# A change to a kernel

A Trainium2 kernel in raw Bass. Each change is traced through the code before it is run; then its result is given, and at the end why.

## The inputs

From the reference program:

~~~python
kernel_name = 'mk_lm_tower_d1_tok_ids256_r4_c7116a'
~~~

The reference program's inputs, by name, type and shape:

~~~text
x: int32 [64, 128]
L0_tok_emb_table: float32 [1024, 64]
L0_tok_Wq: float32 [64, 64]
L0_tok_bq: float32 [64]
L0_tok_Wk: float32 [64, 64]
L0_tok_bk: float32 [64]
L0_tok_Wv: float32 [64, 64]
L0_tok_bv: float32 [64]
L0_attn_W_qkv: float32 [64, 192]
L0_attn_b_qkv: float32 [192]
L0_attn_W_out: float32 [64, 64]
L0_attn_b_out: float32 [64]
L0_ffn_gate_w: float32 [64, 16]
L0_ffn_gate_b: float32 [16]
L0_ffn_w1: float32 [16, 64, 128]
L0_ffn_b1: float32 [16, 128]
L0_ffn_w2: float32 [16, 128, 64]
L0_ffn_b2: float32 [16, 64]
L0_ffn_gamma: float32 [64]
L0_ffn_beta: float32 [64]
~~~

## The kernel

This version passes the check below. Parts that the changes do not touch are left out, as marked.

~~~python
from contextlib import ExitStack
import concourse.bass as bass
from concourse import mybir
F32 = mybir.dt.float32
F32R = mybir.dt.float32r
I32 = mybir.dt.int32
U32 = mybir.dt.uint32
ACT = mybir.ActivationFunctionType
ALU = mybir.AluOpType
AX = mybir.AxisListType
P = 128
CHUNK = 4
PAIRS = CHUNK // 2
SLOTS = 8
Z_BANKS = 3
RING = 4
PARTS = 4
LN_EPS = 1e-5
SUM_EPS = 1e-7
NORM_EPS = 1e-12
class Chunk:
    def __init__(self, number, half, parity):
        self.number, self.half, self.parity = number, half, parity
    def at(self, per_chunk, n):
        return self.number * per_chunk + n
    def before(self, per_chunk, n=None):
        if isinstance(self.number, int) and self.number == 0:
            return None
        return (self.number - 1) * per_chunk + (per_chunk if n is None else n)
class Step:
    def __init__(self, k, chunks, m=None):
        def chunk(off):
            n = k + off
            if m is not None:
                return Chunk(2 * m + n, m + n // 2, n % 2)
            return Chunk(n, n // 2, n % 2) if 0 <= n < chunks else None
        self.old, self.moe, self.gate, self.linear, self.attend, self.fetch = (chunk(o) for o in range(-1, 5))
        self.at = {"old": self.old, "moe": self.moe, "gate": self.gate, "linear": self.linear,
                   "attend": self.attend, "fetch": self.fetch}
def steps(engine, chunks, body):
    first, last = 2, (chunks - 4) // 2 * 2
    for k in range(-4, first):
        body(Step(k, chunks))
    with engine.Fori(first // 2, last // 2) as m:
        body(Step(0, chunks, m))
        body(Step(1, chunks, m))
    for k in range(last, chunks + 1):
        body(Step(k, chunks))
def wait(engine, semaphore, value):
    if value is not None:
        engine.wait_ge(semaphore, value)
def build(nc, x, emb, Wq, bq, Wk, bk, Wv, bv, W_qkv, b_qkv, W_out, b_out,
          gate_w, gate_b, w1, b1, w2, b2, gamma, beta, out):
    SEQS, T = x.shape
    VOCAB, C = emb.shape
    E, _, F = w1.shape
    CHUNKS = SEQS // CHUNK
    TOK = CHUNK * T
    VT = VOCAB // P
    GW = 200
    assert T == P and F == P and C == 64 and E == 2 * SLOTS and CHUNKS % 2 == 0
    SCORE_SCALE = float(C) ** -0.5
    KV_SCALE = float(T) ** -0.5
    SMALL = 16 * 12
    N_CONST = 13
    gates_dram = [nc.dram_tensor(f"gates{i}", (E, TOK), F32, kind="Internal").ap() for i in range(2)]
    table = nc.dram_tensor("qkv_table", (VOCAB, 3 * C), F32, kind="Internal").ap()
    with ExitStack() as ctx:
        def sb(name, shape, dt=F32):
            return ctx.enter_context(nc.sbuf_tensor(name, shape, dt))
        def ps(name):
            return ctx.enter_context(nc.psum_tensor(name, [P, 512], F32))
        def sem(name):
            return ctx.enter_context(nc.semaphore(name))
        bank_a, bank_b, bank_c, bank_d, bank_acc = (ps(n) for n in ("bank_a", "bank_b", "bank_c", "bank_d", "bank_acc"))
        bank_z = [ps(f"bank_z{i}") for i in range(Z_BANKS)]
        ident = sb("ident", [P, P])
        ident2 = sb("ident2", [P, C])
        iota = sb("iota", [P, E])
        iota_i = sb("iota_i", [P, E], I32)
        ident2_r = sb("ident2_r", [P, C], F32R)
        ones = sb("ones", [P, 1])
        minus_half = sb("minus_half", [P, CHUNK])
        tok_w = sb("tok_w", [C + 1, 3 * C])
        qkv_w = sb("qkv_w", [C + 1, 3 * C])
        wout = sb("wout", [C, C])
        wv_t = sb("wv_t", [C, C + 1])
        qk_mean = sb("qk_mean", [C + 1, 2])
        gate_s = sb("gate_s", [P, E])
        gate_bias = sb("gate_bias", [P, E])
        w1_raw = sb("w1_raw", [P, E * F])
        w1_hi = sb("w1_hi", [P, E * F], F32R)
        w1_lo = sb("w1_lo", [P, E * F], F32R)
        w2_s = sb("w2_s", [P, E, C])
        b1_s = sb("b1_s", [E, F])
        b1_neg = sb("b1_neg", [P, E])
        b1_diag = sb("b1_diag", [P, E, E])
        b2_s = sb("b2_s", [E, C])
        gate_const = sb("gate_const", [E, C])
# ... lines 100 to 102 left out
        emb_s = sb("emb_s", [P, VT, C])
        emb_t = sb("emb_t", [C + 1, VOCAB])
        table_s = sb("table_s", [P, VT, 3 * C])
# ... lines 106 to 129 left out
        q2n_t = sb("q2n_t", [P, PAIRS, P])
        k_max = sb("k_max", [P, PAIRS])
        k_rn = sb("k_rn", [P, PAIRS])
        kv = sb("kv", [P, PAIRS, C])
        h2 = [sb(f"h2{i}", [P, CHUNK, C]) for i in range(2)]
        h2b = [sb(f"h2b{i}", [P, CHUNK, C]) for i in range(2)]
        x3 = sb("x3", [P, CHUNK, C])
        x3_parts = sb("x3_parts", [P, CHUNK, 2, C])
        x3_t = [sb(f"x3_t{i}", [P, TOK], F32R) for i in range(2)]
        logits = sb("logits", [P, CHUNK, E])
        top = sb("top", [P, CHUNK, 8])
        top_at = sb("top_at", [P, CHUNK, 8], U32)
        gap = sb("gap", [P, CHUNK])
        gap_exp = sb("gap_exp", [P, CHUNK])
        gap_sum = sb("gap_sum", [P, CHUNK])
        top_w = sb("top_w", [P, CHUNK, 2])
        chosen = sb("chosen", [P, CHUNK, 2, E])
        weighed = sb("weighed", [P, CHUNK, 2, E])
        gates = sb("gates", [P, CHUNK, E])
# ... lines 149 to 163 left out
        emb_in = sem("emb_in")
        tokw_in = sem("tokw_in")
        small_in = sem("small_in")
# ... lines 167 to 173 left out
        table_mm = sem("table_mm")
        table_ev = sem("table_ev")
        table_out = sem("table_out")
        centred = sem("centred")
        split = sem("split")
        b_turned = sem("b_turned")
        b1_set = sem("b1_set")
        fused = sem("fused")
# ... lines 182 to 219 left out
        gate_step = sem("gate_step")
# ... lines 221 to 226 left out
        x3_low = sem("x3_low")
        pool_gate = sem("pool_gate")
        h2b_done = sem("h2b_done")
        yg_done = sem("yg_done")
        res_done = sem("res_done")
        gathered = [sem(f"gathered{i}") for i in range(2)]
        gates_out = [sem(f"gates_out{i}") for i in range(2)]
        spread_in = [[sem(f"spread_in{i}_{n}") for n in range(PARTS)] for i in range(2)]
        stored = sem("stored")
        N_Q, N_K, N_LN, N_GATE = 4, 2, 4, 6 + 2 * CHUNK
        def fixed(engine):
            engine.nop(nofuse=True)
        block = ctx.enter_context(nc.Block())
        @block.sync
        def _(sp):
            sp.dma_start(x_s[:], x).then_inc(x_in, 16)
            sp.dma_start(emb_s[:], emb.rearrange("(t p) c -> p t c", p=P)).then_inc(emb_in, 16)
            for i, (w, b) in enumerate(((Wq, bq), (Wk, bk), (Wv, bv))):
                sp.dma_start(tok_w[0:C, i * C:(i + 1) * C], w).then_inc(tokw_in, 16)
                sp.dma_start(tok_w[C:C + 1, i * C:(i + 1) * C], b.rearrange("(a c) -> a c", a=1)).then_inc(tokw_in, 16)
            sp.dma_start(qkv_w[0:C, :], W_qkv).then_inc(small_in, 16)
            sp.dma_start(qkv_w[C:C + 1, :], b_qkv.rearrange("(a c) -> a c", a=1)).then_inc(small_in, 16)
            sp.dma_start(wout[:], W_out).then_inc(small_in, 16)
            sp.dma_start(out_bias[:], b_out.partition_broadcast(P)).then_inc(small_in, 16)
            sp.dma_start(b1_s[:], b1).then_inc(small_in, 16)
            sp.dma_start(b2_s[:], b2).then_inc(small_in, 16)
            sp.dma_start(w2_s[:], w2.rearrange("e f c -> f e c")).then_inc(small_in, 16)
            for half in range(2):
                sp.dma_start(gate_s[half * C:(half + 1) * C, :], gate_w).then_inc(small_in, 16)
                sp.dma_start(w1_raw[half * C:(half + 1) * C, :].rearrange("c (e f) -> c e f", e=E),
                             w1.rearrange("e c f -> c e f")).then_inc(w1_in, 16)
            sp.dma_start(gate_bias[:], gate_b.partition_broadcast(P)).then_inc(small_in, 16)
            sp.dma_start(gamma_s[:], gamma.partition_broadcast(P)).then_inc(small_in, 16)
            sp.dma_start(beta_s[:], beta.partition_broadcast(P)).then_inc(small_in, 16)
            sp.wait_ge(table_ev, VT)
            sp.dma_start(table.rearrange("(t p) c -> p t c", p=P), table_s[:]).then_inc(table_out, 16)
            def body(st):
                if st.gate:
                    c = st.gate
                    sp.wait_ge(gates_copied, c.at(1, 1))
                    fixed(sp)
                    if not (isinstance(c.number, int) and c.number < 2):
                        sp.wait_ge(hidden_ready, (c.number - 1) * E)
                    sp.dma_start(gates_dram[c.parity], gates_t[c.parity][:]).then_inc(gates_out[c.parity], 16)
                    sp.wait_ge(gates_out[c.parity], 16 * (c.half + 1))
                    n = E // PARTS
                    for i in range(PARTS):
                        rows = gates_dram[c.parity][i * n:(i + 1) * n, :].rearrange("e t -> (e t)")
                        sp.dma_start(spread[c.parity][:, i * n * TOK:(i + 1) * n * TOK], rows.partition_broadcast(P))\
                          .then_inc(spread_in[c.parity][i], 16)
                if st.old:
                    c = st.old
                    sp.wait_ge(res_done, c.at(1, 1))
                    fixed(sp)
                    rows = out[bass.ds(c.number * CHUNK, CHUNK), :, :].rearrange("s t c -> t s c")
                    sp.dma_start(rows, res[:]).then_inc(stored, 16)
            steps(sp, CHUNKS, body)
            sp.wait_ge(stored, 16 * CHUNKS)
        @block.gpsimd
        def _(pool):
# ... lines 287 to 295 left out
            pool.wait_ge(const_set, 6)
            nc.gpsimd.affine_select(out=ident2[:], in_=ident2[:], compare_op=ALU.not_equal, fill=1.0, base=-C,
                                    pattern=[[-1, C]], channel_multiplier=1).then_inc(const_set, 1)
            nc.gpsimd.tensor_copy(iota[:], iota_i[:]).then_inc(const_set, 1)
            nc.gpsimd.memset(ones[:], 1.0).then_inc(const_set, 1)
            nc.gpsimd.memset(b1_diag[:], 0.0).then_inc(const_set, 1)
            nc.gpsimd.memset(x1[:, :, C:C + 1], 1.0).then_inc(const_set, 1)
            nc.gpsimd.memset(gath[0][:, :, 3 * C:3 * C + 1], 1.0).then_inc(const_set, 1)
            nc.gpsimd.memset(gath[1][:, :, 3 * C:3 * C + 1], 1.0).then_inc(const_set, 1)
            pool.wait_ge(small_in, SMALL)
            pool.wait_ge(table_out, 16)
            pool.wait_ge(tok_set, 1)
            def gather(c, first, last):
                if first == 0:
                    if not (isinstance(c.number, int) and c.number < 2):
                        pool.wait_ge(pv_done, c.number - 1)
                        pool.wait_ge(gathered[c.parity], 16 * CHUNK * c.half)
                    nc.gpsimd.tensor_copy(rows_now[c.parity][:], tok_id[:, bass.ds(c.number * CHUNK, CHUNK)])\
                      .then_inc(rows_set, 1)
                    pool.wait_ge(rows_set, c.at(1, 1))
                    fixed(pool)
                for s in range(first, last):
                    nc.gpsimd.indirect_dma_start(
                        gath[c.parity][:, s, 0:3 * C], None, table,
                        bass.IndirectOffsetOnAxis(ap=rows_now[c.parity][:, s:s + 1], axis=0),
                    ).then_inc(gathered[c.parity], 16)
            def ln_factors(i, c):
                pool.wait_ge(ln_stat[i], c.at(2 * CHUNK, 2 * CHUNK))
                fixed(pool)
                nc.gpsimd.tensor_scalar(var[i][:], mv[i][:, :, 1], LN_EPS, None, ALU.add).then_inc(ln_pool[i], 1)
                nc.gpsimd.tensor_scalar(neg_mean[i][:], mv[i][:, :, 0], -1.0, None, ALU.mult).then_inc(ln_pool[i], 1)
                pool.wait_ge(ln_pool[i], c.at(N_LN, 1))
                nc.gpsimd.tensor_tensor(rstd[i][:], var[i][:], minus_half[:], ALU.pow).then_inc(ln_pool[i], 1)
                pool.wait_ge(ln_pool[i], c.at(N_LN, 3))
                nc.gpsimd.tensor_tensor(shift[i][:], neg_mean[i][:], rstd[i][:], ALU.mult).then_inc(ln_pool[i], 1)
            def low_parts(c):
                pool.wait_ge(x3_high, c.at(1, 1))
                wait(pool, x3_turned, c.before(1))
                nc.gpsimd.tensor_tensor(x3_parts[:, :, 1, :], x3[:], x3_parts[:, :, 0, :], ALU.subtract)\
                  .then_inc(x3_low, 1)
            def q_factors(c):
                pool.wait_ge(q4_done, c.at(CHUNK, CHUNK))
                fixed(pool)
                nc.gpsimd.tensor_scalar(q4_max[:], q4_sum[:], NORM_EPS ** 2, None, ALU.max).then_inc(q_pool, 1)
                pool.wait_ge(q_pool, c.at(3, 1))
                nc.gpsimd.tensor_tensor(q_rn[:], q4_max[:], minus_half[:], ALU.pow).then_inc(q_pool, 1)
                pool.wait_ge(q_pool, c.at(3, 2))
                wait(pool, q2n_done, c.before(CHUNK))
                nc.gpsimd.tensor_tensor(q_scale[:], q_rn[:], sq_rec[:, 0:CHUNK], ALU.mult).then_inc(q_pool, 1)
            def k_factors(c):
                pool.wait_ge(k_step, c.at(N_K, 1))
                nc.gpsimd.tensor_tensor(k_rn[:], k_max[:], minus_half[:, 0:PAIRS], ALU.pow).then_inc(k_pool, 1)
            def add_out_bias(c):
                pool.wait_ge(h1_step, c.at(2, 2))
                if not (isinstance(c.number, int) and c.number < 2):
                    pool.wait_ge(h2_done, 2 * (c.number - 1))
                nc.gpsimd.tensor_tensor(h1b[c.parity][:], h1[:], out_bias[:].unsqueeze(1).to_broadcast([P, CHUNK, C]),
                                        ALU.add).then_inc(h1b_done, 1)
            def add_beta(c):
                pool.wait_ge(h2_done, c.at(2, 2))
                if not (isinstance(c.number, int) and c.number < 2):
                    pool.wait_ge(res_done, c.number - 1)
                nc.gpsimd.tensor_tensor(h2b[c.parity][:], h2[c.parity][:],
                                        beta_s[:].unsqueeze(1).to_broadcast([P, CHUNK, C]),
                                        ALU.add).then_inc(h2b_done, 1)
            def make_gates(c):
                pool.wait_ge(gate_step, c.at(N_GATE, N_GATE))
                nc.gpsimd.tensor_tensor(weighed[:], chosen[:], top_w[:].unsqueeze(3).to_broadcast([P, CHUNK, 2, E]),
                                        ALU.mult).then_inc(pool_gate, 1)
                pool.wait_ge(pool_gate, c.at(2, 1))
                wait(pool, gates_turned, c.before(1))
                nc.gpsimd.tensor_tensor(gates[:], weighed[:, :, 0, :], weighed[:, :, 1, :], ALU.add)\
                  .then_inc(pool_gate, 1)
            def result(c):
                pool.wait_ge(yn_done, c.at(CHUNK, CHUNK))
                nc.gpsimd.tensor_tensor(yg[:], yn[:], gamma_s[:].unsqueeze(1).to_broadcast([P, CHUNK, C]),
                                        ALU.mult).then_inc(yg_done, 1)
                pool.wait_ge(yg_done, c.at(1, 1))
                wait(pool, stored, c.before(16))
                nc.gpsimd.tensor_tensor(res[:], yg[:], h2b[c.parity][:], ALU.add).then_inc(res_done, 1)
            def body(st):
                if st.gate:
                    low_parts(st.gate)
                if st.fetch:
                    gather(st.fetch, 0, 3)
                if st.linear:
                    q_factors(st.linear)
                if st.moe:
                    add_beta(st.moe)
                if st.linear:
                    k_factors(st.linear)
                if st.attend:
                    add_out_bias(st.attend)
                if st.fetch:
                    gather(st.fetch, 3, 4)
                if st.gate:
                    make_gates(st.gate)
                if st.attend:
                    ln_factors(0, st.attend)
                if st.old:
                    ln_factors(2, st.old)
                if st.linear:
                    ln_factors(1, st.linear)
                if st.old:
                    result(st.old)
            steps(pool, CHUNKS, body)
        @block.scalar
        def _(act):
            for t in range(VT):
                act.wait_ge(table_mm, t + 1)
                nc.scalar.copy(table_s[:, t, :], (bank_b if t % 2 == 0 else bank_c)[:, 0:3 * C]).then_inc(table_ev, 1)
            def normalise(i, c, dst, src, done):
                act.wait_ge(ln_pool[i], c.at(N_LN, N_LN))
                for s in range(CHUNK):
                    nc.scalar.activation(dst[:, s, :], src[:, s, :], ACT.Identity, bias=shift[i][:, s:s + 1],
                                         scale=rstd[i][:, s:s + 1]).then_inc(done, 1)
            def copy_acc(c):
                act.wait_ge(hidden_used, c.at(E, E))
                wait(act, acc_turned, c.before(1))
                nc.scalar.copy(acc[:], bank_acc[:]).then_inc(acc_copied, 1)
            def copy_qk(c):
                act.wait_ge(qk_turned, c.at(1, 1))
                wait(act, scored, c.before(1))
                for i in range(2):
                    nc.scalar.copy(qk_t[:, i, :], bank_a[i * C:(i + 1) * C, :]).then_inc(qk_copied, 1)
            def exp_scores(c):
                act.wait_ge(scored, c.at(1, 1))
                wait(act, pv_done, c.before(1))
                nc.scalar.activation(probs[:].rearrange("p s t -> p (s t)"), bank_a[:], ACT.Exp, scale=SCORE_SCALE)\
                  .then_inc(exp_done, 1)
            def norm_h1(c):
                wait(act, x1_turned, c.before(1))
                normalise(0, c, x1[:, :, 0:C], h1, x1_done)
            def copy_x1(c):
                act.wait_ge(x1_turned, c.at(1, 1))
                wait(act, qkv_done, c.before(1))
                nc.scalar.copy(x1_t[:], bank_a[0:C + 1, :]).then_inc(x1_copied, 1)
            def square_qk(c):
                act.wait_ge(qkv_done, c.at(1, 1))
                wait(act, q_step, c.before(N_Q, N_Q))
                wait(act, kv_done, c.before(1))
                for half, bank in ((0, bank_b), (1, bank_c)):
                    both = bank[:, 0:2 * 3 * C].rearrange("p (s n) -> p s n", s=2)
                    nc.scalar.activation(sq[:, 2 * half:2 * half + 2, :], both[:, :, 0:2 * C], ACT.Square)\
                      .then_inc(squared, 1)
                    nc.scalar.copy(v[:, 2 * half:2 * half + 2, :], both[:, :, 2 * C:3 * C]).then_inc(v_copied, 1)
            def fourth_q(c):
                act.wait_ge(q_step, c.at(N_Q, 3))
                wait(act, q_pool, c.before(3))
                for s in range(CHUNK):
                    nc.scalar.activation(q4[:, s, :], sq[:, s, 0:C], ACT.Square, scale=sq_rec[:, s:s + 1],
                                         accum_out=q4_sum[:, s:s + 1]).then_inc(q4_done, 1)
            def fourth_k(c):
                act.wait_ge(q_step, c.at(N_Q, 4))
                wait(act, kv_done, c.before(1))
                nc.scalar.activation(k4[:], k2[:], ACT.Square).then_inc(k4_done, 1)
            def norm_q(c):
                act.wait_ge(q_pool, c.at(3, 3))
                wait(act, q_turned, c.before(1))
                for s in range(CHUNK):
                    half, pair = s // PAIRS, s % PAIRS
                    nc.scalar.activation(q2n[:, pair, half, :], sq[:, s, 0:C], ACT.Identity, scale=q_scale[:, s:s + 1])\
                      .then_inc(q2n_done, 1)
            def copy_q(c):
                act.wait_ge(q_turned, c.at(1, 1))
                wait(act, t2_done, c.before(1))
                nc.scalar.copy(q2n_t[:].rearrange("p a t -> p (a t)"), bank_d[:, 0:2 * P]).then_inc(q_copied, 1)
            def norm_h2(c):
                wait(act, x3_low, c.before(1))
                normalise(1, c, x3, h2[c.parity], x3_done)
                act.wait_ge(x3_done, c.at(CHUNK, CHUNK))
                wait(act, x3_turned, c.before(1))
                nc.scalar.copy(x3_parts[:, :, 0, :].bitcast(F32R), x3[:]).then_inc(x3_high, 1)
            def copy_x3(c):
                act.wait_ge(x3_turned, c.at(1, 1))
                if not (isinstance(c.number, int) and c.number < 2):
                    act.wait_ge(hidden_used, (c.number - 1) * E)
                nc.scalar.copy(x3_t[c.parity][:], bank_d[:]).then_inc(x3_copied, 1)
            def exp_gap(c):
                act.wait_ge(gate_step, c.at(N_GATE, 2 + 2 * CHUNK))
                nc.scalar.activation(gap_exp[:], gap[:], ACT.Exp).then_inc(gap_done, 1)
            def copy_gates(c):
                act.wait_ge(gates_turned, c.at(1, 1))
                if not (isinstance(c.number, int) and c.number < 2):
                    act.wait_ge(gates_out[c.parity], 16 * c.half)
                    act.wait_ge(hidden_used, (c.number - 1) * E)
                nc.scalar.copy(gates_t[c.parity][:], bank_a[0:E, :]).then_inc(gates_copied, 1)
            def norm_y(c):
                wait(act, yg_done, c.before(1))
                normalise(2, c, yn, y, yn_done)
# ... lines 486 to 490 left out
            def body(st):
                for what, stage in plan:
                    if st.at[stage]:
                        what(st.at[stage])
            steps(act, CHUNKS, body)
        @block.vector
        def _(dve):
            dve.wait_ge(x_in, 16)
            nc.vector.tensor_copy(x_f[:], x_s[:]).then_inc(x_f_set, 1)
            nc.vector.memset(emb_t[C:C + 1, :], 1.0).then_inc(emb_t_set, 1)
            dve.wait_ge(x_turned, 1)
            nc.vector.tensor_copy(tok_id[:], bank_d[:, 0:SEQS]).then_inc(tok_set, 1)
            for half in range(2):
                dve.wait_ge(emb_turned, 1 + half)
                nc.vector.tensor_copy(emb_t[0:C, half * 512:(half + 1) * 512],
                                      (bank_a if half == 0 else bank_acc)[0:C, :]).then_inc(emb_t_set, 1)
            dve.wait_ge(small_in, SMALL)
            nc.vector.tensor_reduce(qk_mean[:], qkv_w[:, 0:2 * C].rearrange("p (a c) -> p a c", a=2), AX.X, ALU.add)\
              .then_inc(centred, 1)
# ... lines 510 to 512 left out
            for i in range(2):
                nc.vector.tensor_scalar(qkv_w[:, i * C:(i + 1) * C], qkv_w[:, i * C:(i + 1) * C],
                                        qk_mean[:, i:i + 1], None, ALU.subtract).then_inc(centred, 1)
            dve.wait_ge(b_turned, 1)
            nc.vector.tensor_copy(wv_t[:], bank_z[0][0:C, 0:C + 1]).then_inc(b1_set, 1)
            nc.vector.tensor_scalar(b1_neg[:], bank_z[0][:, 128:128 + E], -1.0, None, ALU.mult).then_inc(b1_set, 1)
            dve.wait_ge(const_set, N_CONST)
            nc.vector.tensor_copy(b1_diag[:].rearrange("p a b -> p (a b)")[:, 0:E * E:E + 1],
                                  bank_z[0][:, 128:128 + E]).then_inc(b1_set, 1)
            dve.wait_ge(fused, 1)
            nc.vector.tensor_copy(qkv_w[:, 2 * C:3 * C], bank_z[1][0:C + 1, 0:C]).then_inc(fused_set, 1)
            dve.wait_ge(fused, 2)
            nc.vector.tensor_tensor(gate_const[:], bank_z[2][0:E, 0:C], b2_s[:], ALU.add).then_inc(fused_set, 1)
            nc.vector.tensor_copy(ident2_r[:], ident2[:]).then_inc(split, 1)
            dve.wait_ge(w1_in, 32)
            nc.vector.tensor_copy(w1_hi[:], w1_raw[:]).then_inc(split, 1)
            dve.wait_ge(split, 2)
            nc.vector.tensor_tensor(w1_lo[:], w1_raw[:], w1_hi[:].bitcast(F32), ALU.subtract).then_inc(split, 1)
            def ln_stats(i, c, src):
                for s in range(CHUNK):
                    nc.vector.bn_stats(stats[i][:, s, :], src[:, s, :]).then_inc(ln_stat[i], 1)
            def ln_means(i, c):
                dve.wait_ge(ln_stat[i], c.at(2 * CHUNK, CHUNK))
                wait(dve, ln_pool[i], c.before(N_LN))
                fixed(dve)
                for s in range(CHUNK):
                    nc.vector.bn_aggr(mv[i][:, s, :], stats[i][:, s, :]).then_inc(ln_stat[i], 1)
# ... lines 540 to 549 left out
            pv = bank_a[:, 0:CHUNK * (C + 1)].rearrange("p (s c) -> p s c", s=CHUNK)
            def prob_sums(c):
                dve.wait_ge(pv_done, c.at(1, 1))
                nc.vector.reciprocal(rsum[:], pv[:, :, C]).then_inc(h1_step, 1)
            def attended(c):
                dve.wait_ge(h1_step, c.at(2, 1))
                wait(dve, h1b_done, c.before(1))
                wait(dve, x1_done, c.before(CHUNK))
                nc.vector.tensor_tensor(h1[:], pv[:, :, 0:C], rsum[:].unsqueeze(2).to_broadcast([P, CHUNK, C]),
                                        ALU.mult).then_inc(h1_step, 1)
            def h1_stats(c):
                dve.wait_ge(h1_step, c.at(2, 2))
                ln_stats(0, c, h1)
            def h1_means(c):
                ln_means(0, c)
            def sum_squares(c):
                dve.wait_ge(squared, c.at(2, 2))
                nc.vector.tensor_reduce(sq_sum[:].rearrange("p (a s) -> p s a", a=2),
                                        sq[:].rearrange("p s (a c) -> p s a c", a=2), AX.X, ALU.add).then_inc(q_step, 1)
            def invert_sums(c):
                dve.wait_ge(q_step, c.at(N_Q, 1))
                nc.vector.tensor_scalar(sq_sum[:], sq_sum[:], SUM_EPS, None, ALU.add).then_inc(q_step, 1)
                dve.wait_ge(q_step, c.at(N_Q, 2))
                wait(dve, q_pool, c.before(3))
                nc.vector.reciprocal(sq_rec[:], sq_sum[:]).then_inc(q_step, 1)
            def scale_k(c):
                dve.wait_ge(q_step, c.at(N_Q, 3))
                wait(dve, kv_done, c.before(1))
                nc.vector.tensor_tensor(k2[:], sq[:, :, C:2 * C],
                                        sq_rec[:, CHUNK:2 * CHUNK].unsqueeze(2).to_broadcast([P, CHUNK, C]),
                                        ALU.mult).then_inc(q_step, 1)
            def k_norms(c):
                dve.wait_ge(kv_done, c.at(1, 1))
                wait(dve, k_pool, c.before(1))
                nc.vector.tensor_scalar(k_max[:], kv_bank[:, PAIRS * C:PAIRS * (C + 1)], NORM_EPS ** 2, None, ALU.max)\
                  .then_inc(k_step, 1)
            def norm_kv(c):
                dve.wait_ge(k_pool, c.at(1, 1))
                wait(dve, t2_done, c.before(1))
                nc.vector.scalar_tensor_tensor(kv[:], kv_bank[:, 0:PAIRS * C].rearrange("p (a c) -> p a c", a=PAIRS),
                                               KV_SCALE, k_rn[:].unsqueeze(2).to_broadcast([P, PAIRS, C]),
                                               ALU.mult, ALU.mult).then_inc(k_step, 1)
            def residual(c):
                dve.wait_ge(t2_done, c.at(1, 1))
                dve.wait_ge(h1b_done, c.at(1, 1))
                if not (isinstance(c.number, int) and c.number < 2):
                    dve.wait_ge(h2b_done, c.number - 1)
                for half, bank in ((0, bank_b), (1, bank_c)):
                    v_part = bank[:, 0:2 * 3 * C].rearrange("p (s n) -> p s n", s=2)[:, :, 2 * C:3 * C]
                    nc.vector.tensor_tensor(h2[c.parity][:, 2 * half:2 * half + 2, :], v_part,
                                            h1b[c.parity][:, 2 * half:2 * half + 2, :], ALU.add)\
                      .then_inc(h2_done, 1)
            def h2_stats(c):
                dve.wait_ge(h2_done, c.at(2, 2))
                ln_stats(1, c, h2[c.parity])
            def h2_means(c):
                ln_means(1, c)
            def add_gate_bias(c):
                dve.wait_ge(logits_done, c.at(1, 1))
                nc.vector.tensor_tensor(logits[:], bank_d[:, 0:CHUNK * E].rearrange("p (s e) -> p s e", s=CHUNK),
                                        gate_bias[:].unsqueeze(1).to_broadcast([P, CHUNK, E]), ALU.add)\
                  .then_inc(gate_step, 1)
            def largest(c):
                dve.wait_ge(gate_step, c.at(N_GATE, 1))
                fixed(dve)
                for s in range(CHUNK):
                    nc.vector.max(top[:, s, :], logits[:, s, :]).then_inc(gate_step, 1)
            def places(c):
                dve.wait_ge(gate_step, c.at(N_GATE, 1 + CHUNK))
                fixed(dve)
                for s in range(CHUNK):
                    nc.vector.max_index(top_at[:, s, :], top[:, s, :], logits[:, s, :]).then_inc(gate_step, 1)
                nc.vector.tensor_tensor(gap[:], top[:, :, 1], top[:, :, 0], ALU.subtract).then_inc(gate_step, 1)
            def choose(c):
                dve.wait_ge(gate_step, c.at(N_GATE, 1 + 2 * CHUNK))
                wait(dve, pool_gate, c.before(2))
                nc.vector.tensor_tensor(chosen[:], iota[:].unsqueeze(1).unsqueeze(1).to_broadcast([P, CHUNK, 2, E]),
                                        top_at[:, :, 0:2].unsqueeze(3).to_broadcast([P, CHUNK, 2, E]),
                                        ALU.is_equal).then_inc(gate_step, 1)
                dve.wait_ge(gap_done, c.at(1, 1))
                nc.vector.tensor_scalar(gap_sum[:], gap_exp[:], 1.0, None, ALU.add).then_inc(gate_step, 1)
                dve.wait_ge(gate_step, c.at(N_GATE, 4 + 2 * CHUNK))
                nc.vector.reciprocal(top_w[:, :, 0], gap_sum[:]).then_inc(gate_step, 1)
            def second_weight(c):
                dve.wait_ge(gate_step, c.at(N_GATE, 5 + 2 * CHUNK))
                nc.vector.tensor_tensor(top_w[:, :, 1], gap_exp[:], top_w[:, :, 0], ALU.mult).then_inc(gate_step, 1)
            def add_halves(c):
                dve.wait_ge(acc_turned, c.at(1, 1))
                wait(dve, yn_done, c.before(CHUNK))
                nc.vector.tensor_reduce(y[:], bank_a[:].rearrange("p (s a c) -> p s c a", s=CHUNK, a=2), AX.X, ALU.add)\
                  .then_inc(y_done, 1)
            def y_stats(c):
                dve.wait_ge(y_done, c.at(1, 1))
                ln_stats(2, c, y)
            def y_means(c):
                ln_means(2, c)
            plan = [
                [],
                [(sum_squares, "linear")],
                [(invert_sums, "linear")],
                [(scale_k, "linear")],
                [(prob_sums, "attend"), (add_gate_bias, "gate")],
                [(attended, "attend"), (largest, "gate"), (k_norms, "linear")],
                [(places, "gate")],
                [(norm_kv, "linear"), (h1_stats, "attend"), (choose, "gate")],
                [(second_weight, "gate"), (h1_means, "attend"), (add_halves, "old")],
                [(y_stats, "old")],
                [(y_means, "old")],
                [(residual, "linear")],
                [(h2_stats, "linear")],
                [(h2_means, "linear")],
# ... lines 661 to 663 left out
            def body(st):
                for e in range(E):
                    if st.moe:
                        expert(st.moe, e)
                    for what, stage in plan[e]:
                        if st.at[stage]:
                            what(st.at[stage])
            steps(dve, CHUNKS, body)
        @block.tensor
        def _(pe):
            pe.wait_ge(const_set, N_CONST)
            pe.wait_ge(x_f_set, 1)
            pe.transpose(bank_d[:, 0:SEQS], x_f[:], ident[0:SEQS, 0:SEQS]).then_inc(x_turned, 1)
            pe.wait_ge(emb_in, 16)
            for t in range(VT):
                bank = bank_a if t < VT // 2 else bank_acc
                ins = pe.transpose(bank[0:C, t % (VT // 2) * P:(t % (VT // 2) + 1) * P], emb_s[:, t, :], ident[:])
                if t % (VT // 2) == VT // 2 - 1:
                    ins.then_inc(emb_turned, 1)
            pe.wait_ge(tokw_in, 6 * 16)
            for t in range(VT):
                pe.wait_ge(emb_t_set, 2 + t // (VT // 2))
                if t >= 2:
                    pe.wait_ge(table_ev, t - 1)
                pe.matmul((bank_b if t % 2 == 0 else bank_c)[:, 0:3 * C], emb_t[:, t * P:(t + 1) * P], tok_w[:],
                          start=True, stop=True).then_inc(table_mm, 1)
            pe.wait_ge(small_in, SMALL)
            pe.transpose(bank_z[0][0:C, 0:C + 1], qkv_w[:, 2 * C:3 * C], ident[0:C + 1, 0:C + 1])
            pe.transpose(bank_z[0][:, 128:128 + E], b1_s[:], ident[0:E, 0:E]).then_inc(b_turned, 1)
            pe.wait_ge(b1_set, 3)
            pe.matmul(bank_z[1][0:C + 1, 0:C], wv_t[:], wout[:], start=True, stop=True).then_inc(fused, 1)
            for e in range(E):
                ins = pe.matmul(bank_z[2][0:E, 0:C], b1_diag[:, e, :], w2_s[:, e, :], start=(e == 0), stop=(e == E - 1))
            ins.then_inc(fused, 1)
            pe.wait_ge(fused_set, 2)
            pe.wait_ge(centred, 4)
            def half_of(s):
                return s // PAIRS, s % PAIRS
            order = [0, 2, 1, 3]
            def turn_qk(st):
                c = st.fetch
                if st.attend:
                    pe.wait_ge(x1_copied, st.attend.at(1, 1))
                pe.wait_ge(gathered[c.parity], 64 * (c.half + 1))
                for s in range(CHUNK):
                    ins = pe.transpose(bank_a[:, s * P:(s + 1) * P], gath[c.parity][:, s, 0:2 * C], ident[:])
                ins.then_inc(qk_turned, 1)
            def scores(c):
                pe.wait_ge(qk_copied, c.at(2, 2))
                for s in range(CHUNK):
                    cols = slice(s * P, (s + 1) * P)
                    ins = pe.matmul(bank_a[:, cols], qk_t[:, 1, cols], qk_t[:, 0, cols], start=True, stop=True)
                ins.then_inc(scored, 1)
            def p_v(c):
                pe.wait_ge(exp_done, c.at(1, 1))
                for s in range(CHUNK):
                    ins = pe.matmul(bank_a[:, s * (C + 1):(s + 1) * (C + 1)], probs[:, s, :],
                                    gath[c.parity][:, s, 2 * C:3 * C + 1], start=True, stop=True)
                ins.then_inc(pv_done, 1)
            def turn_acc(st):
                pe.wait_ge(acc_copied, st.old.at(1, 1))
                if st.attend:
                    pe.wait_ge(h1_step, st.attend.at(2, 2))
                for s in range(CHUNK):
                    ins = pe.transpose(bank_a[:, s * P:(s + 1) * P], acc[:, s * P:(s + 1) * P], ident[:])
                ins.then_inc(acc_turned, 1)
            def turn_gates(st):
                pe.wait_ge(pool_gate, st.gate.at(2, 2))
                if st.old:
                    pe.wait_ge(y_done, st.old.at(1, 1))
                elif st.attend:
                    pe.wait_ge(h1_step, st.attend.at(2, 2))
                for s in range(CHUNK):
                    ins = pe.transpose(bank_a[0:E, s * P:(s + 1) * P], gates[:, s, :], ident[:])
                ins.then_inc(gates_turned, 1)
            def turn_x1(st):
                pe.wait_ge(x1_done, st.attend.at(CHUNK, CHUNK))
                if st.gate:
                    pe.wait_ge(gates_copied, st.gate.at(1, 1))
                for s in range(CHUNK):
                    ins = pe.transpose(bank_a[0:C + 1, s * P:(s + 1) * P], x1[:, s, :], ident[:])
                ins.then_inc(x1_turned, 1)
            def q_k_v(st):
                pe.wait_ge(x1_copied, st.attend.at(1, 1))
                if st.linear:
                    pe.wait_ge(h2_done, st.linear.at(2, 2))
                for s in range(CHUNK):
                    half, pair = half_of(s)
                    ins = pe.matmul((bank_b, bank_c)[half][:, pair * 3 * C:(pair + 1) * 3 * C],
                                    x1_t[:, s * P:(s + 1) * P], qkv_w[:], start=(pair == 0), stop=(pair == PAIRS - 1),
                                    skip_group_check=True)
                ins.then_inc(qkv_done, 1)
            def turn_x3(c):
                pe.wait_ge(x3_low, c.at(1, 1))
                for s in range(CHUNK):
                    ins = pe.transpose(bank_d[:, s * P:(s + 1) * P],
                                       x3_parts[:, s, :, :].rearrange("p a c -> p (a c)"), ident[:])
                ins.then_inc(x3_turned, 1)
            def gate_logits(c):
                pe.wait_ge(x3_copied, c.at(1, 1))
                for s in range(CHUNK):
                    ins = pe.matmul(bank_d[:, s * E:(s + 1) * E], x3_t[c.parity][:, s * P:(s + 1) * P].bitcast(F32),
                                    gate_s[:], start=True, stop=True)
                ins.then_inc(logits_done, 1)
            def k_v(st):
                c = st.linear
                pe.wait_ge(v_copied, c.at(2, 2))
                pe.wait_ge(k4_done, c.at(1, 1))
                if st.gate:
                    pe.wait_ge(gate_step, st.gate.at(N_GATE, 1))
                for s in order:
                    half, pair = half_of(s)
                    rows = slice(half * C, (half + 1) * C)
                    pe.matmul(bank_d[rows, pair * C:(pair + 1) * C], k2[:, s, :], v[:, s, :], start=True, stop=True)
                    ins = pe.matmul(bank_d[rows, PAIRS * C + pair:PAIRS * C + pair + 1], k4[:, s, :], ones[:],
                                    start=True, stop=True)
                ins.then_inc(kv_done, 1)
            def turn_q(c):
                pe.wait_ge(q2n_done, c.at(CHUNK, CHUNK))
                pe.wait_ge(k_step, c.at(N_K, N_K))
                for pair in range(PAIRS):
                    ins = pe.transpose(bank_d[:, pair * P:(pair + 1) * P],
                                       q2n[:, pair, :, :].rearrange("p h c -> p (h c)"), ident[:])
                ins.then_inc(q_turned, 1)
            def add_t2(c):
                pe.wait_ge(q_copied, c.at(1, 1))
                for s in order:
                    half, pair = half_of(s)
                    rows = slice(half * C, (half + 1) * C)
                    at = pair * 3 * C + 2 * C
                    ins = pe.matmul((bank_b, bank_c)[half][:, at:at + C], q2n_t[rows, pair, :], kv[rows, pair, :],
                                    start=False, stop=True, skip_group_check=True)
                ins.then_inc(t2_done, 1)
            def hidden_mm(c, e):
                if e >= Z_BANKS:
                    pe.wait_ge(hidden_ready, c.at(E, e - Z_BANKS + 1))
                elif c.before(E) is not None:
                    last = max(n for n in range(E) if n % Z_BANKS == e % Z_BANKS)
                    pe.wait_ge(hidden_ready, c.before(E, last + 1))
                for i, w in enumerate((w1_hi, w1_lo)):
                    ins = pe.matmul(bank_z[e % Z_BANKS][:], w[:, e * F:(e + 1) * F], x3_t[c.parity][:],
                                    start=(i == 0), stop=(i == 1))
                ins.then_inc(z_ready, 1)
            def out_mm(c, j):
                if j == 0:
# ... lines 809 to 816 left out
                for e in (2 * j, 2 * j + 1):
                    half = e % 2
                    pe.wait_ge(hidden_ready, c.at(E, e + 1))
                    pe.matmul(bank_acc[half * C:(half + 1) * C, :], w2_s[:, e, :], hidden[e % RING][:],
                              start=False, stop=(e >= E - 2), skip_group_check=True).then_inc(hidden_used, 1)
            def of(stage, what):
                return stage, lambda st: what(st.at[stage])
            plan = [
                ([], [of("attend", scores)]),
                ([of("gate", turn_x3)], [of("gate", gate_logits)]),
                ([of("attend", p_v)], [("linear", k_v)]),
                ([], [("old", turn_acc)]),
                ([of("linear", turn_q)], []),
                ([of("linear", add_t2), ("gate", turn_gates)], []),
                ([], [("attend", turn_x1)]),
                ([("attend", q_k_v)], [("fetch", turn_qk)]),
            ]
            def body(st):
                if st.moe and isinstance(st.moe.number, int) and st.moe.number == 0:
                    pe.wait_ge(split, 3)
                for j in range(SLOTS):
                    if st.moe:
                        hidden_mm(st.moe, 2 * j)
                        hidden_mm(st.moe, 2 * j + 1)
                    for n in range(2):
                        if n == 1 and st.moe and j > 0:
                            out_mm(st.moe, j - 1)
                        for stage, what in plan[j][n]:
                            if st.at[stage]:
                                what(st)
                if st.moe:
                    out_mm(st.moe, SLOTS - 1)
            steps(pe, CHUNKS, body)
_INS = ["x", "L0_tok_emb_table", "L0_tok_Wq", "L0_tok_bq", "L0_tok_Wk", "L0_tok_bk", "L0_tok_Wv", "L0_tok_bv",
        "L0_attn_W_qkv", "L0_attn_b_qkv", "L0_attn_W_out", "L0_attn_b_out", "L0_ffn_gate_w", "L0_ffn_gate_b",
        "L0_ffn_w1", "L0_ffn_b1", "L0_ffn_w2", "L0_ffn_b2", "L0_ffn_gamma", "L0_ffn_beta"]
def kernel(**inputs):
# ... lines 854 to 859 left out
    for name in _INS:
        a = np.ascontiguousarray(inputs[name])
        arrays[f"in_{name}"] = a
        args.append(nc.dram_tensor(f"in_{name}", a.shape, _mybir.dt.from_np(a.dtype), kind="ExternalInput").ap())
    shape = (*inputs["x"].shape, inputs["L0_tok_emb_table"].shape[1])
    args.append(nc.dram_tensor("out_0", shape, _mybir.dt.float32, kind="ExternalOutput").ap())
# ... lines 866 to 869 left out
~~~

## The check

Each version is built for the chip and then run in the instruction-level simulator with its race detector on. The run must end, and the outputs must be finite and agree with the reference within bounds. A version can fail by a data race, a semaphore race, a deadlock, NaN or inf, wrong values, a read of memory that it has not written, or a refusal by the build. The simulator fills memory that was never written with NaN and refuses most reads of bytes that still belong to an earlier tile.

## Change 1, to the kernel above

~~~diff
--- before.py
+++ after.py
@@ -74,6 +74,7 @@
             return ctx.enter_context(nc.semaphore(name))
         bank_a, bank_b, bank_c, bank_d, bank_acc = (ps(n) for n in ("bank_a", "bank_b", "bank_c", "bank_d", "bank_acc"))
         bank_z = [ps(f"bank_z{i}") for i in range(Z_BANKS)]
+        table_banks = [bank_b, bank_c, bank_z[1], bank_z[2]]
         ident = sb("ident", [P, P])
         ident2 = sb("ident2", [P, C])
         iota = sb("iota", [P, E])
@@ -87,6 +88,7 @@
         wv_t = sb("wv_t", [C, C + 1])
         qk_mean = sb("qk_mean", [C + 1, 2])
         gate_s = sb("gate_s", [P, E])
+        gate_parts = sb("gate_parts", [P, 2 * E], F32R)
         gate_bias = sb("gate_bias", [P, E])
         w1_raw = sb("w1_raw", [P, E * F])
         w1_hi = sb("w1_hi", [P, E * F], F32R)
@@ -136,6 +138,7 @@
         x3 = sb("x3", [P, CHUNK, C])
         x3_parts = sb("x3_parts", [P, CHUNK, 2, C])
         x3_t = [sb(f"x3_t{i}", [P, TOK], F32R) for i in range(2)]
+        logits_low = sb("logits_low", [P, CHUNK, E])
         logits = sb("logits", [P, CHUNK, E])
         top = sb("top", [P, CHUNK, 8])
         top_at = sb("top_at", [P, CHUNK, 8], U32)
@@ -233,14 +236,14 @@
         gates_out = [sem(f"gates_out{i}") for i in range(2)]
         spread_in = [[sem(f"spread_in{i}_{n}") for n in range(PARTS)] for i in range(2)]
         stored = sem("stored")
-        N_Q, N_K, N_LN, N_GATE = 4, 2, 4, 6 + 2 * CHUNK
+        N_Q, N_K, N_LN, N_GATE = 4, 2, 4, 7 + 2 * CHUNK
         def fixed(engine):
             engine.nop(nofuse=True)
         block = ctx.enter_context(nc.Block())
         @block.sync
         def _(sp):
+            sp.dma_start(emb_s[:], emb.rearrange("(t p) c -> p t c", p=P)).then_inc(emb_in, 16)
             sp.dma_start(x_s[:], x).then_inc(x_in, 16)
-            sp.dma_start(emb_s[:], emb.rearrange("(t p) c -> p t c", p=P)).then_inc(emb_in, 16)
             for i, (w, b) in enumerate(((Wq, bq), (Wk, bk), (Wv, bv))):
                 sp.dma_start(tok_w[0:C, i * C:(i + 1) * C], w).then_inc(tokw_in, 16)
                 sp.dma_start(tok_w[C:C + 1, i * C:(i + 1) * C], b.rearrange("(a c) -> a c", a=1)).then_inc(tokw_in, 16)
@@ -258,8 +261,10 @@
             sp.dma_start(gate_bias[:], gate_b.partition_broadcast(P)).then_inc(small_in, 16)
             sp.dma_start(gamma_s[:], gamma.partition_broadcast(P)).then_inc(small_in, 16)
             sp.dma_start(beta_s[:], beta.partition_broadcast(P)).then_inc(small_in, 16)
-            sp.wait_ge(table_ev, VT)
-            sp.dma_start(table.rearrange("(t p) c -> p t c", p=P), table_s[:]).then_inc(table_out, 16)
+            for t in range(0, VT, 2):
+                sp.wait_ge(table_ev, t + 2)
+                sp.dma_start(table[t * P:(t + 2) * P, :].rearrange("(t p) c -> p t c", p=P), table_s[:, t:t + 2, :])\
+                  .then_inc(table_out, 16)
             def body(st):
                 if st.gate:
                     c = st.gate
@@ -302,8 +307,7 @@
             nc.gpsimd.memset(x1[:, :, C:C + 1], 1.0).then_inc(const_set, 1)
             nc.gpsimd.memset(gath[0][:, :, 3 * C:3 * C + 1], 1.0).then_inc(const_set, 1)
             nc.gpsimd.memset(gath[1][:, :, 3 * C:3 * C + 1], 1.0).then_inc(const_set, 1)
-            pool.wait_ge(small_in, SMALL)
-            pool.wait_ge(table_out, 16)
+            pool.wait_ge(table_out, 16 * VT // 2)
             pool.wait_ge(tok_set, 1)
             def gather(c, first, last):
                 if first == 0:
@@ -346,6 +350,8 @@
                 pool.wait_ge(k_step, c.at(N_K, 1))
                 nc.gpsimd.tensor_tensor(k_rn[:], k_max[:], minus_half[:, 0:PAIRS], ALU.pow).then_inc(k_pool, 1)
             def add_out_bias(c):
+                if isinstance(c.number, int) and c.number == 0:
+                    pool.wait_ge(small_in, SMALL)
                 pool.wait_ge(h1_step, c.at(2, 2))
                 if not (isinstance(c.number, int) and c.number < 2):
                     pool.wait_ge(h2_done, 2 * (c.number - 1))
@@ -403,7 +409,7 @@
         def _(act):
             for t in range(VT):
                 act.wait_ge(table_mm, t + 1)
-                nc.scalar.copy(table_s[:, t, :], (bank_b if t % 2 == 0 else bank_c)[:, 0:3 * C]).then_inc(table_ev, 1)
+                nc.scalar.copy(table_s[:, t, :], table_banks[t % 4][:, 0:3 * C]).then_inc(table_ev, 1)
             def normalise(i, c, dst, src, done):
                 act.wait_ge(ln_pool[i], c.at(N_LN, N_LN))
                 for s in range(CHUNK):
@@ -472,7 +478,7 @@
                     act.wait_ge(hidden_used, (c.number - 1) * E)
                 nc.scalar.copy(x3_t[c.parity][:], bank_d[:]).then_inc(x3_copied, 1)
             def exp_gap(c):
-                act.wait_ge(gate_step, c.at(N_GATE, 2 + 2 * CHUNK))
+                act.wait_ge(gate_step, c.at(N_GATE, 3 + 2 * CHUNK))
                 nc.scalar.activation(gap_exp[:], gap[:], ACT.Exp).then_inc(gap_done, 1)
             def copy_gates(c):
                 act.wait_ge(gates_turned, c.at(1, 1))
@@ -524,9 +530,13 @@
             dve.wait_ge(fused, 2)
             nc.vector.tensor_tensor(gate_const[:], bank_z[2][0:E, 0:C], b2_s[:], ALU.add).then_inc(fused_set, 1)
             nc.vector.tensor_copy(ident2_r[:], ident2[:]).then_inc(split, 1)
+            nc.vector.tensor_copy(gate_parts[:, 0:E], gate_s[:]).then_inc(split, 1)
+            dve.wait_ge(split, 2)
+            nc.vector.tensor_tensor(gate_parts[:, E:2 * E], gate_s[:], gate_parts[:, 0:E].bitcast(F32), ALU.subtract)\
+              .then_inc(split, 1)
             dve.wait_ge(w1_in, 32)
             nc.vector.tensor_copy(w1_hi[:], w1_raw[:]).then_inc(split, 1)
-            dve.wait_ge(split, 2)
+            dve.wait_ge(split, 4)
             nc.vector.tensor_tensor(w1_lo[:], w1_raw[:], w1_hi[:].bitcast(F32), ALU.subtract).then_inc(split, 1)
             def ln_stats(i, c, src):
                 for s in range(CHUNK):
@@ -604,34 +614,39 @@
                 ln_stats(1, c, h2[c.parity])
             def h2_means(c):
                 ln_means(1, c)
+            logit_parts = bank_d[:, 0:CHUNK * 2 * E].rearrange("p (s a e) -> p s a e", s=CHUNK, a=2)
             def add_gate_bias(c):
                 dve.wait_ge(logits_done, c.at(1, 1))
-                nc.vector.tensor_tensor(logits[:], bank_d[:, 0:CHUNK * E].rearrange("p (s e) -> p s e", s=CHUNK),
+                nc.vector.tensor_tensor(logits_low[:], logit_parts[:, :, 1, :],
                                         gate_bias[:].unsqueeze(1).to_broadcast([P, CHUNK, E]), ALU.add)\
                   .then_inc(gate_step, 1)
+            def add_parts(c):
+                dve.wait_ge(gate_step, c.at(N_GATE, 1))
+                nc.vector.tensor_tensor(logits[:], logit_parts[:, :, 0, :], logits_low[:], ALU.add)\
+                  .then_inc(gate_step, 1)
             def largest(c):
-                dve.wait_ge(gate_step, c.at(N_GATE, 1))
+                dve.wait_ge(gate_step, c.at(N_GATE, 2))
                 fixed(dve)
                 for s in range(CHUNK):
                     nc.vector.max(top[:, s, :], logits[:, s, :]).then_inc(gate_step, 1)
             def places(c):
-                dve.wait_ge(gate_step, c.at(N_GATE, 1 + CHUNK))
+                dve.wait_ge(gate_step, c.at(N_GATE, 2 + CHUNK))
                 fixed(dve)
                 for s in range(CHUNK):
                     nc.vector.max_index(top_at[:, s, :], top[:, s, :], logits[:, s, :]).then_inc(gate_step, 1)
                 nc.vector.tensor_tensor(gap[:], top[:, :, 1], top[:, :, 0], ALU.subtract).then_inc(gate_step, 1)
             def choose(c):
-                dve.wait_ge(gate_step, c.at(N_GATE, 1 + 2 * CHUNK))
+                dve.wait_ge(gate_step, c.at(N_GATE, 2 + 2 * CHUNK))
                 wait(dve, pool_gate, c.before(2))
                 nc.vector.tensor_tensor(chosen[:], iota[:].unsqueeze(1).unsqueeze(1).to_broadcast([P, CHUNK, 2, E]),
                                         top_at[:, :, 0:2].unsqueeze(3).to_broadcast([P, CHUNK, 2, E]),
                                         ALU.is_equal).then_inc(gate_step, 1)
                 dve.wait_ge(gap_done, c.at(1, 1))
                 nc.vector.tensor_scalar(gap_sum[:], gap_exp[:], 1.0, None, ALU.add).then_inc(gate_step, 1)
-                dve.wait_ge(gate_step, c.at(N_GATE, 4 + 2 * CHUNK))
+                dve.wait_ge(gate_step, c.at(N_GATE, 5 + 2 * CHUNK))
                 nc.vector.reciprocal(top_w[:, :, 0], gap_sum[:]).then_inc(gate_step, 1)
             def second_weight(c):
-                dve.wait_ge(gate_step, c.at(N_GATE, 5 + 2 * CHUNK))
+                dve.wait_ge(gate_step, c.at(N_GATE, 6 + 2 * CHUNK))
                 nc.vector.tensor_tensor(top_w[:, :, 1], gap_exp[:], top_w[:, :, 0], ALU.mult).then_inc(gate_step, 1)
             def add_halves(c):
                 dve.wait_ge(acc_turned, c.at(1, 1))
@@ -648,7 +663,7 @@
                 [(sum_squares, "linear")],
                 [(invert_sums, "linear")],
                 [(scale_k, "linear")],
-                [(prob_sums, "attend"), (add_gate_bias, "gate")],
+                [(add_gate_bias, "gate"), (prob_sums, "attend"), (add_parts, "gate")],
                 [(attended, "attend"), (largest, "gate"), (k_norms, "linear")],
                 [(places, "gate")],
                 [(norm_kv, "linear"), (h1_stats, "attend"), (choose, "gate")],
@@ -683,9 +698,9 @@
             pe.wait_ge(tokw_in, 6 * 16)
             for t in range(VT):
                 pe.wait_ge(emb_t_set, 2 + t // (VT // 2))
-                if t >= 2:
-                    pe.wait_ge(table_ev, t - 1)
-                pe.matmul((bank_b if t % 2 == 0 else bank_c)[:, 0:3 * C], emb_t[:, t * P:(t + 1) * P], tok_w[:],
+                if t >= 4:
+                    pe.wait_ge(table_ev, t - 3)
+                pe.matmul(table_banks[t % 4][:, 0:3 * C], emb_t[:, t * P:(t + 1) * P], tok_w[:],
                           start=True, stop=True).then_inc(table_mm, 1)
             pe.wait_ge(small_in, SMALL)
             pe.transpose(bank_z[0][0:C, 0:C + 1], qkv_w[:, 2 * C:3 * C], ident[0:C + 1, 0:C + 1])
@@ -762,15 +777,15 @@
             def gate_logits(c):
                 pe.wait_ge(x3_copied, c.at(1, 1))
                 for s in range(CHUNK):
-                    ins = pe.matmul(bank_d[:, s * E:(s + 1) * E], x3_t[c.parity][:, s * P:(s + 1) * P].bitcast(F32),
-                                    gate_s[:], start=True, stop=True)
+                    ins = pe.matmul(bank_d[:, s * 2 * E:(s + 1) * 2 * E], x3_t[c.parity][:, s * P:(s + 1) * P],
+                                    gate_parts[:], start=True, stop=True)
                 ins.then_inc(logits_done, 1)
             def k_v(st):
                 c = st.linear
                 pe.wait_ge(v_copied, c.at(2, 2))
                 pe.wait_ge(k4_done, c.at(1, 1))
                 if st.gate:
-                    pe.wait_ge(gate_step, st.gate.at(N_GATE, 1))
+                    pe.wait_ge(gate_step, st.gate.at(N_GATE, 2))
                 for s in order:
                     half, pair = half_of(s)
                     rows = slice(half * C, (half + 1) * C)
@@ -832,8 +847,8 @@
                 ([("attend", q_k_v)], [("fetch", turn_qk)]),
             ]
             def body(st):
-                if st.moe and isinstance(st.moe.number, int) and st.moe.number == 0:
-                    pe.wait_ge(split, 3)
+                if st.gate and isinstance(st.gate.number, int) and st.gate.number == 0:
+                    pe.wait_ge(split, 5)
                 for j in range(SLOTS):
                     if st.moe:
                         hidden_mm(st.moe, 2 * j)
~~~

### Trace

1. The hunks, in order.
 - `table_banks = [bank_b, bank_c, bank_z[1], bank_z[2]]`: names four existing PSUM banks.
 - `gate_parts` [128, 32] F32R and `logits_low` [128, 4, 16]: new SBUF tensors.
 - `N_GATE` goes from 14 to 15.
 - SP: the `emb_s` load is issued before `x_s`. The table store becomes VT/2 stores on `table_out`.
 - Pool: the `small_in` wait moves into `add_out_bias` for chunk 0. The `table_out` target changes.
 - ACT: the table copy reads `table_banks[t % 4]`. The `exp_gap` target moves.
 - DVE: two `gate_parts` instructions on `split`. `add_gate_bias` writes `logits_low`, `add_parts` is new, later `gate_step` targets move, and the plan of slot 4 changes.
 - PE: the table matmuls use four banks with a wait four behind. `gate_logits` uses F32R, 32 columns per sequence. `k_v` waits for 2. `split` is waited to 5 at gate chunk 0.

2. SP loads. `x_in` and `emb_in` are separate semaphores, each with one DMA, so swapping the issues changes no count.

3. Table stores. The emb transposes fill two halves of 512 columns, so VOCAB = 1024 and VT = 8. The stores wait for `table_ev` 2, 4, 6, 8 and send `table_s[:, t:t + 2, :]`, whose copies are those counted. Four DMAs add 64 and Pool waits for `16 * VT // 2` = 64. The Trainium skill warns that an intermediate value on a semaphore shared by DMAs in flight says nothing about one of them; 64 is the full total, so all four have landed before the first gather.

4. The moved `small_in` wait. Could Pool read a small input too early? `gather` uses `tok_id`, `rows_now` and `table`. `out_bias` is first read in `add_out_bias` for attend chunk 0, at step k = -3, where the number is a Python int and the wait is emitted. `beta_s` is read at k = 0 and `gamma_s` at k = 1, both later on Pool. Covered.

5. `split`. The increments: `ident2_r` 1, high part of `gate_parts` 2, then `dve.wait_ge(split, 2)`, low part 3, `w1_hi` 4, `dve.wait_ge(split, 4)`, `w1_lo` 5. `gate_s` arrived under DVE's earlier `small_in` wait. PE waits for 5 at k = -1, before `gate_logits` of chunk 0 and before `hidden_mm` at k = 0. Both parts are ready at their first read.

6. `gate_logits`. Both operands are F32R, as for `hidden_mm`. `x3_t` holds high parts on rows 0..63 and low parts on 64..127, and `gate_s` is repeated on both halves, so columns 0..15 give x·g_high and 16..31 give x·g_low. Output for s = 3 ends at column 128 of `bank_d`, inside one bank of 512 fp32. The view `(s a e)` matches that layout, and the sum of both parts plus bias restores the logits. Each instruction of DVE takes only one PSUM input.

7. `gate_step` per chunk: 1 `add_gate_bias`, 2 `add_parts`, 3..6 `max`, 7..10 `max_index`, 11 `gap`, 12 `chosen`, 13 `gap_sum`, 14 reciprocal, 15 `second_weight`. The waits are 1, 2, 2 + 4 = 6, 10, 11 in `exp_gap`, 13, 14, and `N_GATE` = 15 in `make_gates`. All name the right producer. Is `logits_low` overwritten early in the next chunk? `largest` waited for 2, so its only reader had finished. `k_v` overwrites `bank_d` after 2, which covers both PSUM reads.

8. Slot 4 order on DVE: `add_gate_bias`, `prob_sums`, `add_parts`. PE issues `gate_logits` in slot 1, `p_v` in slot 2, then `k_v`, so both DVE waits name work ahead of the PE wait for 2. Only `attended`, in slot 5, needs `prob_sums`, so moving `add_gate_bias` ahead of it delays no producer of `logits_done`. ACT's plan is left out, but no new cycle follows from this swap.

9. Table matmuls inside their loop. t = 0..3 go to `bank_b`, `bank_c`, `bank_z[1]`, `bank_z[2]`. At t = 4 PE waits for `table_ev` 1, the copy of t = 0. At t = 6 it waits for 3, the copy of t = 2, which read `bank_z[1]`. At t = 7 it waits for 4, the copy of t = 3. Reuse inside the loop is ordered.

10. What writes these banks after the loop? The last users are t = 4 in `bank_b`, 5 in `bank_c`, 6 in `bank_z[1]`, 7 in `bank_z[2]`. For `bank_b` and `bank_c` the next PE write is `q_k_v`, after `x1_copied`, which ACT increments behind its table copies in a strict FIFO. For `bank_z[1]` the next write is `pe.matmul(bank_z[1][0:C + 1, 0:C], wv_t[:], wout[:], ...)`. For `bank_z[2]` it is the `b1_diag` loop into `bank_z[2][0:E, 0:C]`.

11. Is ACT's copy of t = 6 ordered before that matmul? The copy waits for `table_mm` 7 and then increments `table_ev` to 7. PE's largest wait on `table_ev` is 4. Afterwards PE waits only for `small_in` and `b1_set` 3. The three `b1_set` increments are DVE instructions that wait for `b_turned` (PE), `const_set` (Pool) and, before that, `small_in`, `emb_turned` and `x_turned`. None comes from ACT or from SP's table stores, and `small_in` comes from loads issued before any `table_ev` wait. The omitted DVE lines 510 to 512 stand between the `qk_mean` reduction and the subtractions; the printed lines show no `table_ev` wait on DVE.

12. The bytes overlap: ACT reads partitions 0..127, columns 0..191 of `bank_z[1]`, and PE writes partitions 0..64, columns 0..63. The same holds for t = 7 in `bank_z[2]` against partitions 0..15, columns 0..63, because `fused` and `b1_set` bring no ACT event either. The Trainium skill's PSUM page asks for a semaphore guard by bank and quadrant, since a TensorE write against a ScalarE access there is a collision. In the earlier version the table used only `bank_b` and `bank_c`, so no such guard was needed.

13. Could timing close it? DVE's three instructions and PE's two transposes lie between, so the copies may often finish first, but that is duration and not an ordering. `start=True` on the matmul overwrites what ACT may still read, and the table rows of t = 6 and t = 7 would then be wrong.

14. Weighing. The gate split, its counts, the moved waits and the stores all hold. The unordered pair is ACT's read of `bank_z[1]` at t = 6 against the `fused` matmul, with a second pair in `bank_z[2]`. It lies in the set-up code, ahead of the gate split. The forecast is a data race reported there. The remaining doubt is a wait hidden in the omitted lines, or a detector that sees the accesses only as they fall in time.

Verdict before the run: it fails with a data race (chance of passing: 12 in 100).

### Result

The version failed with a data race.

~~~text
PsumBankConflict: PSUM bank conflict (core 0): PE WRITE(bank_z1) and the earlier Activation READ(bank_z1) both use PSUM bank 6, partitions 0-31, and nothing orders them: the earlier instruction is Activation instruction #7 and engine PE is only synchronized with Activation instructions through #4.
Prior Instruction I-960 : ACT TensorCopy wait:S[table_mm]>=7 out=[dt.float32@table_s_set+1152:[[1536, 128], [1, 192]]] in=[dt.float32@bank_z1_set:[[512, 128], [1, 192]]]  update:S[table_ev]++1
Current Instruction I-2998 :  PE Matmult wait:S[b1_set]>=3 out=[dt.float32@bank_z1_set:[[512, 65], [1, 64]]] in=[dt.float32@wout_set:[[64, 64], [1, 64]], dt.float32@wv_t_set:[[65, 64], [1, 65]]] start_tensor_calc=True stop_tensor_calc=True tile_size=(64, 128) tile_position=(0, 0)  update:S[fused]++1
~~~

## Trying a fix

Steps 11 and 12 found this fault: I-960 is ACT's seventh table copy, t = 6, waiting for `table_mm` 7; I-2998 is the `fused` matmul into `bank_z[1]`. PE's `table_ev` knowledge stops at 4. It needs `VT` before both reused banks.

~~~diff
--- before.py
+++ after.py
@@ -706,4 +706,5 @@
             pe.transpose(bank_z[0][0:C, 0:C + 1], qkv_w[:, 2 * C:3 * C], ident[0:C + 1, 0:C + 1])
             pe.transpose(bank_z[0][:, 128:128 + E], b1_s[:], ident[0:E, 0:E]).then_inc(b_turned, 1)
+            pe.wait_ge(table_ev, VT)
             pe.wait_ge(b1_set, 3)
             pe.matmul(bank_z[1][0:C + 1, 0:C], wv_t[:], wout[:], start=True, stop=True).then_inc(fused, 1)
~~~

The wait for all eight copies stands before the first write to `bank_z[1]` and, in PE order, to `bank_z[2]`. All table matmuls precede it, and the ACT copies wait only for `table_mm`, so no cycle arises. No increment is added and no total moves. What remains is a second fault that the set-up race hid, in the split gate or the left-out plan; its counts agreed in the trace. Chance of passing: 90 in 100.

The patched version passed the check.

The run confirms that the patched version passes, and no further fault showed; it was not run on a chip. The patch cures the fault and keeps all of change 1. It holds the `fused` matmul for the t = 7 copy too, though `bank_z[1]` needs only `table_ev` 7, and gives up that overlap. Waits for 7 there and for 8 before the `b1_diag` loop would be narrower. No run tested the `bank_z[2]` pair alone.

## Why change 1 failed

The deciding rule, that accesses of two engines to one bank and quadrant need an ordering, is in the Trainium skill's PSUM page. Before the change the table used only `bank_b` and `bank_c`, whose next PE write stands behind `x1_copied`.

That page says an overlap raises `PSUM_COLLISION` and colliding reads mostly return wrong data. On a chip nothing orders the pair in the failing version, so it can be harmed when timing lets them meet; not run.

The trace in hindsight. The forecast was right, and steps 11 and 12 decided it. The recount holds: VT = 8, 64 on `table_out`, `split` to 5, `gate_step` to 15, column 128 of `bank_d`. Step 11 left DVE lines 510 to 512 open; the message settles that they bring PE no later ACT event. Step 14's doubt about the detector is settled too. Step 8 rested partly on ACT's plan, which is left out; the patched version, which keeps that order, supports it. The second pair, in `bank_z[2]`, is ordered in the patched version by the same added wait.

To carry over. When a set-up loop is given more PSUM banks to rotate through, find for each bank the last reader of the loop and the next writer after it, and check that a wait or a chain of waits orders that reader before that writer, through the reader's own increment or that of a later compute instruction or drain of the same in-order engine. The wait inside the loop is not enough by itself, since it stops short by the number of banks.
